# Graph network layers over 50000 nodes and 12500 edges

A Trainium2 kernel in raw Bass, and a series of changes to it. Each change is traced through the code, then its result is given.

Each engine runs its own instruction queue through the same staged walk over groups of 512 rows, 98 node groups and then 25 edge groups, with groups lagging each other by up to four steps. `run_pipeline`, `passes` and `node_passes` each unroll some steps with literal indices and put the others into hardware loops with two steps per turn. In the first pipeline the vector engine makes statistics and sums, gpsimd raises variances to a power and gathers or scatters rows, the tensor engine multiplies and transposes, the scalar engine applies activations, and the sync queue loads and stores. Many buffers have two slots chosen by `b`, while others such as `w["x1"]`, `nma` and `vin2` have one. Counting semaphores order reads and writes, and `ge` drops a wait only when its count is a Python integer that is not above 0.

## The inputs

The reference program's inputs, by name, type and shape:

~~~text
x: float32 [50000, 128]
src: int32 [12500]
dst: int32 [12500]
edge_attr_128: float32 [12500, 128]
edge_type_8: int32 [12500]
edge_weight: float32 [12500]
L0_gnn_g1: float32 [128]
L0_gnn_b1: float32 [128]
L0_gnn_g2: float32 [128]
L0_gnn_b2: float32 [128]
L0_gnn_eps_gin: float32 []
L0_gnn_Wg1: float32 [128, 128]
L0_gnn_bg1: float32 [128]
L0_gnn_Wg2: float32 [128, 128]
L0_gnn_bg2: float32 [128]
L0_gnn_Wf1: float32 [128, 512]
L0_gnn_bf1: float32 [512]
L0_gnn_Wf2: float32 [512, 128]
L0_gnn_bf2: float32 [128]
L1_gnn_eps: float32 [1]
L2_gnn_eps: float32 []
L2_gnn_W1: float32 [128, 128]
L2_gnn_b1: float32 [128]
L2_gnn_gamma: float32 [128]
L2_gnn_beta: float32 [128]
L2_gnn_W2: float32 [128, 128]
L2_gnn_b2: float32 [128]
L3_gnn_Wq: float32 [128, 128]
L3_gnn_bq: float32 [128]
L3_gnn_Wk: float32 [128, 128]
L3_gnn_bk: float32 [128]
L3_gnn_Wv: float32 [128, 128]
L3_gnn_bv: float32 [128]
L3_gnn_Wskip: float32 [128, 128]
L3_gnn_bskip: float32 [128]
~~~

## The kernel

This version passes the check below. Parts that the changes do not touch are left out, as marked.

~~~python
from contextlib import ExitStack
import concourse.bass as bass
from concourse import mybir
F32 = mybir.dt.float32
I32 = mybir.dt.int32
U8 = mybir.dt.uint8
ALU = mybir.AluOpType
ACT = mybir.ActivationFunctionType
P = 128
N = 50000
E = 12500
D = 128
DF = 4 * D
R = 4
G = P * R
NG = -(-N // G)
LAST = N - G
SEEN = (NG - 1) * G - LAST
EG = 25
EP = EG * G
ET = EG * R
FAR = 65536
LN_EPS = 1e-5
BN_EPS = 1e-5
SM_SCALE = float(D) ** -0.5
BIG = 1e30
MAP_P = 80
PC = 5
KC = 20
KW = EP // KC
PIPE = NG + EG
MAP_PUT, MAP_GET, PRE_GOT = 2, 12, 24
MAP_PAIRS = ET // PC // 2
# ... lines 34 to 43 left out
def build(nc, a):
    ctx = ExitStack()
    with ctx:
        def sb(name, shape, dt=F32):
            return ctx.enter_context(nc.sbuf_tensor(name, shape, dt))
        def pb(name, shape=(P, G)):
            return ctx.enter_context(nc.psum_tensor(name, list(shape), F32))
        def sem(name):
            return ctx.enter_context(nc.semaphore(name))
        def pair(name):
            return [sem(name + "0"), sem(name + "1")]
        def f(t):
            return t.rearrange("p r d -> p (r d)")
        xA = nc.dram_tensor("table_a", (N + EP, D), F32).ap()
        Y = nc.dram_tensor("table_y", (N + G, D), F32).ap()
        xB = nc.dram_tensor("table_b", (N, D), F32).ap()
        xC = nc.dram_tensor("table_c", (N + EP, D), F32).ap()
        xC_edges = nc.dram_tensor("table_c_edges", (EP, D), F32).ap()
        newest = nc.dram_tensor("newest", (N, 1), I32).ap()
        dst_tab = nc.dram_tensor("dst_sorted", (EP + 2,), I32).ap()
        src_tab = nc.dram_tensor("src_sorted", (EP,), I32).ap()
        perm_tab = nc.dram_tensor("edge_order", (EP,), I32).ap()
# ... lines 66 to 75 left out
        COLS = ["g1", "b1", "g2", "b2", "bg1", "L2b1", "gamma", "beta", "bq", "bk", "bv"]
# ... lines 77 to 100 left out
        X = sb("X", [P, ET, D])
        H = sb("H", [P, ET, D])
        HT = H[:].rearrange("p t d -> p (t d)")
# ... lines 104 to 142 left out
        def rows4(ap):
            return ap.rearrange("(p r) d -> p r d", r=R)
# ... lines 145 to 152 left out
        def ge(eng, s, v):
            if not (isinstance(v, int) and v <= 0):
                eng.wait_ge(s, v)
        def after_wait(eng):
            eng.sem_inc(waited, 1)
        def bcast(t):
            return t[:].unsqueeze(1).to_broadcast([P, R, D])
# ... lines 160 to 183 left out
        CONST = 16 * len(list(const_dmas()))
        POOL_CONST, ROWS_READY, SETUP_DVE = 15, 17, 25
        BN_COV, BN_QUAD, BN_VAR, BN_DONE = 5, 7, 11, 1
        def run_pipeline(fori, step):
            def peeled(first, end):
                for s in range(first, end):
                    at_stage = [Group((s - lag) // 2, (s - lag) % 2, "N" if s - lag < NG else "E")
                                if 0 <= s - lag < PIPE else None for lag in range(5)]
                    step(s // 2, s % 2, *at_stage)
            def looped(first, end, kind, work=None):
                if work is not None or kind == "E":
                    for k in range(2):
                        step(first, k, *(Group(first + (k - lag) // 2, (k - lag) % 2, kind) for lag in range(5)),
                             work=work)
                    first += 1
                with fori(first, end) as i:
                    for k in range(2):
                        step(i, k, *(Group(i + (k - lag) // 2, (k - lag) % 2, kind) for lag in range(5)),
                             work=work)
            peeled(0, 2 * MAP_PUT)
            looped(MAP_PUT, MAP_GET, "N", "put")
            looped(MAP_GET, MAP_GET + MAP_PAIRS, "N", "get")
            looped(MAP_GET + MAP_PAIRS, PRE_GOT, "N")
            looped(PRE_GOT, NG // 2 - 1, "N", "pre")
            for s in (NG - 2, NG - 1):
                step(s // 2, s % 2, *(Group((s - lag) // 2, (s - lag) % 2, "N") for lag in range(5)), work="pre")
            peeled(NG, NG + 4)
            looped((NG + 4) // 2, (PIPE - 1) // 2, "E")
            peeled(PIPE - 1, PIPE + 4)
        def passes(fori, kind, lags, step):
            count = NG if kind == "N" else EG
            def peeled(first, end):
                for s in range(first, end):
                    step(*(Group((s - lag) // 2, (s - lag) % 2, kind) if 0 <= s - lag < count else None
                           for lag in range(lags + 1)))
            first, last = (lags + 1) // 2 + 1, (count - 1) // 2
            peeled(0, 2 * first)
            with fori(first, last) as i:
                for k in range(2):
                    step(*(Group(i + (k - lag) // 2, (k - lag) % 2, kind) for lag in range(lags + 1)))
            peeled(2 * last, count + lags)
        def edge_groups(fori, step):
            passes(fori, "E", 1, step)
        def node_passes(fori, step):
            def peeled(first, end):
                for s in range(first, end):
                    step(*(Group((s - lag) // 2, (s - lag) % 2, "N") if 0 <= s - lag < NG else None
                           for lag in range(5)))
            def looped(first, last, own):
                with fori(first, last) as i:
                    for k in range(2):
                        qs = [Group(i + (k - lag) // 2, (k - lag) % 2, "N") for lag in range(5)]
                        qs[0].own = own
                        step(*qs)
            peeled(0, 6)
            looped(3, EG, True)
            looped(EG, NG // 2 - 1, False)
            peeled(NG - 2, NG + 4)
        def own_pair(p):
            return p.i < EG if isinstance(p.i, int) else p.own
        def tile(ap, q, r):
            return ap[:, span(q * R + r, 1), :].rearrange("p o d -> p (o d)")
        x_loaded = pair("x_loaded")
        attr_got = pair("attr_got")
        var = {n: sem("var_" + n) for n in "123s"}
# ... lines 249 to 275 left out
            def at(self, name, n):
                _, k, total = self.where[name]
                return total * (n - 1) + k if total > 1 else n
# ... lines 279 to 294 left out
        PAIRS_N = NG // 2
        block = ctx.enter_context(nc.Block())
        @block.sync
        def _(sp):
# ... lines 299 to 323 left out
            def step(i, k, fr, mi, ba, ta, od, work=None):
                if fr is not None and fr.kind == "N" and not (isinstance(fr.i, int) and fr.g == NG - 1):
                    load(Group(fr.i + (fr.b + 1) // 2, 1 - fr.b, "N"))
                if ta is not None:
                    sp.wait_ge(xA_made, ta.n)
                    if ta.kind == "N":
                        store_rows(sp, xA, ta, oA[:, ta.b]).then_inc(xA_stored[ta.b], 16)
                        sp.wait_ge(y_made, ta.n)
                        store_rows(sp, Y, ta, oB[:, ta.b]).then_inc(y_stored[ta.b], 16)
                    else:
                        sp.dma_start(edge4(xA[span(N + ta.j * G, G), :]), X[:, span(ta.j * R, R), :]).then_inc(xAe_stored[ta.b], 16)
                if work == "get":
                    c = 2 * (i - MAP_GET) + k
                    sp.wait_ge(map_got[k], 32 * PC * (i - MAP_GET + 1))
                    sp.dma_start(news_i[:, span(c * PC, PC)], newr[:, k, 0:PC]).then_inc(new_kept[k], 16)
                    sp.dma_start(newd_i[:, span(c * PC, PC)], newr[:, k, 8:8 + PC]).then_inc(new_kept[k], 16)
                if work == "pre":
                    sp.wait_ge(pre_got[k], 16 * R * (i - PRE_GOT + 1))
                    after_wait(sp)
                    sp.dma_start((X if k else H)[:, span((i - PRE_GOT) * R, R), :], gr[:, k]).then_inc(pre_kept[k], 16)
# ... lines 344 to 370 left out
            def q2_store(q, _):
                if q is not None:
                    sp.wait_ge(q2["x"], q2.at("x", q.n))
                    sp.dma_start(edge4(xC[span(N + q.g * G, G), :]), X[:, span(q.g * R, R), :]).then_inc(q2_stored[q.b], 16)
                    sp.dma_start(edge4(xC_edges[span(q.g * G, G), :]), X[:, span(q.g * R, R), :]).then_inc(q2_stored[q.b], 16)
            edge_groups(nc.sync.Fori, q2_store)
            def n2_load(p):
# ... lines 378 to 380 left out
                after_wait(sp)
                sp.dma_start(xin[:, p.b], rows4(xB[span(node_row(p), G), :])).then_inc(n2_loaded[p.b], 16)
            def n2_step(p, mi, ba, ta, la):
                if p is not None and not (isinstance(p.i, int) and p.g == NG - 1):
                    n2_load(Group(p.i + (p.b + 1) // 2, 1 - p.b, "N"))
                if ba is not None:
                    sp.wait_ge(n2["xc"], n2.at("xc", ba.n))
                    store_rows(sp, xC, ba, oA[:, ba.b]).then_inc(n2_cst[ba.b], 16)
                if la is not None:
                    sp.wait_ge(n2["o"], n2.at("o", la.n))
                    store_rows(sp, a["out"], la, s2b[:, la.b]).then_inc(n2_ost[la.b], 16)
                if p is not None and p.b == 0 and own_pair(p):
                    sp.wait_ge(own_got, 16 * R * (p.i + 1))
                    after_wait(sp)
                    sp.dma_start(X[:, span(p.i * R, R), :], gr[:, 0]).then_inc(own_kept, 16)
            n2_load(Group(0, 0, "N"))
            node_passes(nc.sync.Fori, n2_step)
            for b in range(2):
                sp.wait_ge(n2_ost[b], 16 * PAIRS_N)
                sp.wait_ge(l3_put[b], 16 * R * ((EG + 1 - b) // 2))
        @block.gpsimd
        def _(pool):
            POOL = nc.gpsimd
# ... lines 404 to 422 left out
            pool.wait_ge(setup_dve, SETUP_DVE)
            def inverse_root(out, in_):
                return POOL.tensor_tensor(out, in_, mhalf[:, 0:in_.shape[-1]], ALU.pow)
            def gather(dst, table, index, s):
                POOL.indirect_dma_start(dst, None, table, bass.IndirectOffsetOnAxis(ap=index, axis=0)).then_inc(s, 16)
            def indices(ring, lst, t, count, s, n):
                POOL.tensor_copy(ring[:, 0:count], lst[:, span(t, count)]).then_inc(s, 1)
                pool.wait_ge(s, n)
                after_wait(pool)
            def attr_gather(j, i, b):
                ge(pool, ta_done, j - 1)
                indices(ixr[:, b], perm_i, j * R, R, ix_attr, j + 1)
                for r in range(R):
                    gather(at[:, b, r, :], a["edge_attr_128"], ixr[:, b, r:r + 1], attr_got[b])
            def step(i, k, fr, mi, ba, ta, od, work=None):
                if fr is not None:
                    pool.wait_ge(var["1"], 3 * fr.n)
                    if fr.kind == "E":
                        pool.wait_ge(var["s"], 3 * (fr.j + 1))
                        ge(pool, xhs_made, fr.j)
                    ge(pool, xh1_made, fr.n - 1)
                    inverse_root(ro[:, 0:8 if fr.kind == "E" else 4], vinc[:, 0:8 if fr.kind == "E" else 4]).then_inc(powc, 1)
                if mi is not None:
                    pool.wait_ge(var["2"], 3 * mi.n)
                    ge(pool, xh2_made, mi.n - 1)
                    inverse_root(r2[:], vin2[:]).then_inc(pow2, 1)
                if work == "put":
                    c = 2 * (i - MAP_PUT) + k
                    ge(pool, map_put[k], 16 * PC * (i - MAP_PUT))
                    indices(ixr[:, k], skip_or_dst, c * PC, PC, ix_put, 2 * c + 1)
                    indices(ixs[:, k], pos_i, c * PC, PC, ix_put, 2 * c + 2)
                    for t in range(PC):
                        POOL.indirect_dma_start(newest, bass.IndirectOffsetOnAxis(ap=ixr[:, k, t:t + 1], axis=0),
                                                ixs[:, k, t:t + 1], None, bounds_check=N - 1,
                                                oob_is_err=False).then_inc(map_put[k], 16)
                if work == "get":
                    c = 2 * (i - MAP_GET) + k
                    for b in range(2):
                        pool.wait_ge(map_put[b], 16 * PC * MAP_PAIRS)
                    ge(pool, new_kept[k], 32 * (i - MAP_GET))
                    indices(ixr[:, k], src_i, c * PC, PC, ix_got, 2 * c + 1)
                    indices(ixs[:, k], dst_i, c * PC, PC, ix_got, 2 * c + 2)
                    for t in range(PC):
                        gather(newr[:, k, t:t + 1], newest, ixr[:, k, t:t + 1], map_got[k])
                        gather(newr[:, k, 8 + t:9 + t], newest, ixs[:, k, t:t + 1], map_got[k])
                if work == "pre":
                    ge(pool, pre_kept[k], 16 * (i - PRE_GOT))
                    indices(ixr[:, k], dst_i if k else src_i, (i - PRE_GOT) * R, R, ix_got,
                            4 * MAP_PAIRS + 2 * (i - PRE_GOT) + k + 1)
                    for r in range(R):
                        gather(gr[:, k, r, :], a["x"], ixr[:, k, r:r + 1], pre_got[k])
                if fr is not None and fr.kind == "E":
                    if isinstance(fr.i, int) and fr.j == 0:
                        attr_gather(0, NG // 2, 0)
                    if not (isinstance(fr.i, int) and fr.j == EG - 1):
                        attr_gather(fr.j + 1, fr.i + (fr.b + 1) // 2, 1 - fr.b)
                if ta is not None and ta.kind == "E":
                    for b in range(2):
                        pool.wait_ge(y_stored[b], 16 * PAIRS_N)
                    ge(pool, y_put[ta.b], 16 * R * (ta.i - NG // 2))
                    indices(ixs[:, ta.b], skip_or_dst, ta.j * R, R, ix_put, 2 * 2 * MAP_PAIRS + ta.j + 1)
                    pool.wait_ge(y_made, ta.n)
                    after_wait(pool)
                    for r in range(R):
                        POOL.indirect_dma_start(Y, bass.IndirectOffsetOnAxis(ap=ixs[:, ta.b, r:r + 1], axis=0),
                                                oB[:, ta.b, r, :], None, bounds_check=N - 1,
                                                oob_is_err=False).then_inc(y_put[ta.b], 16)
                if ba is not None:
                    pool.wait_ge(var["3"], 3 * ba.n)
                    ge(pool, xA_made, ba.n - 2)
                    ge(pool, y_made, ba.n - 2)
                    inverse_root(r3[:, ba.b], vin3[:]).then_inc(pow3, 1)
            run_pipeline(POOL.Fori, step)
            pool.wait_ge(xhs_made, EG)
            POOL.memset(later_mask, 1.0).then_inc(pool_const, 1)
            pool.wait_ge(pool_const, POOL_CONST + 1)
# ... lines 499 to 501 left out
            for b in range(2):
                pool.wait_ge(xA_stored[b], 16 * PAIRS_N)
                pool.wait_ge(xAe_stored[b], 16 * ((EG + 1 - b) // 2))
                pool.wait_ge(new_kept[b], 32 * MAP_PAIRS)
                pool.wait_ge(y_put[b], 16 * R * ((EG + 1 - b) // 2))
            def l1_step(q, before):
                if q is not None:
# ... lines 509 to 522 left out
            def nb_step(p, before):
                if p is not None:
                    pool.wait_ge(nb["var"], 3 * p.n)
                    ge(pool, nb["x"], nb.at("x", p.n - 2))
                    inverse_root(r3[:, p.b], vin_nb[p.b][:]).then_inc(nb["pw"], 1)
            passes(POOL.Fori, "N", 1, nb_step)
            for b in range(2):
# ... lines 530 to 541 left out
            pool.wait_ge(bns["dve"], BN_VAR)
            inverse_root(bn[:, 5:6], bn[:, 4:5]).then_inc(bns["pw"], 1)
            def q2_step(q, mi, ba):
                if mi is not None:
                    pool.wait_ge(q2["var"], 3 * mi.n)
                    ge(pool, q2["x"], q2.at("x", mi.n - 1))
                    inverse_root(r2[:], vin2[:]).then_inc(q2["pw"], 1)
            passes(POOL.Fori, "E", 2, q2_step)
            pool.wait_ge(setup_dve, SETUP_DVE + 3)
            for b in range(2):
                pool.wait_ge(q2_stored[b], 32 * ((EG + 1 - b) // 2))
            def n2_step(p, mi, ba, ta, la):
                if p is not None:
                    pool.wait_ge(n2_loaded[p.b], 16 * (p.i + 1))
                    ge(pool, n2["y"], n2.at("y", p.n - 2))
                    POOL.tensor_tensor(at[:, p.b], xin[:, p.b], xin[:, p.b], ALU.add).then_inc(n2["x2"], 1)
                if ba is not None:
                    pool.wait_ge(n2["xc"], n2.at("xc", ba.n))
                    ge(pool, n2["z"], n2.at("z", ba.n - 1))
                    POOL.tensor_tensor(w["xb"][:], oA[:, ba.b], bcast(bsr), ALU.add).then_inc(n2["xcb"], 1)
                if ta is not None:
                    pool.wait_ge(n2["var2"], 3 * ta.n)
                    ge(pool, n2["o"], n2.at("o", ta.n - 2))
                    inverse_root(r3[:, ta.b], vin3[:]).then_inc(n2["pw2"], 1)
                if p is not None and p.b == 0 and own_pair(p):
                    ge(pool, own_kept, 16 * p.i)
                    indices(ixr[:, 0], newd_edge, p.i * R, R, own_ix, p.i + 1)
                    for r in range(R):
                        gather(gr[:, 0, r, :], xC_edges, ixr[:, 0, r:r + 1], own_got)
                if mi is not None:
                    pool.wait_ge(n2["var"], 3 * mi.n)
                    ge(pool, n2["xc"], n2.at("xc", mi.n - 1))
                    inverse_root(r2[:], vin2[:]).then_inc(n2["pw"], 1)
            node_passes(POOL.Fori, n2_step)
            for b in range(2):
                pool.wait_ge(n2_cst[b], 16 * PAIRS_N)
                pool.wait_ge(n2_ost[b], 16 * PAIRS_N)
            def l3_step(q, mi, ba, ta):
                if q is not None:
                    ge(pool, l3["ts"], l3.at("ts", q.n - 2))
                    indices(ixr[:, q.b], news_i, q.g * R, R, l3["ix"], q.n)
                    for r in range(R):
                        gather(gr[:, q.b, r, :], xC, ixr[:, q.b, r:r + 1], l3_got[q.b])
                if ta is not None:
                    pool.wait_ge(l3["out"], l3.at("out", ta.n))
                    after_wait(pool)
                    ge(pool, l3_put[ta.b], 16 * R * ta.i)
                    indices(put_at[:, ta.b], skip_or_dst, ta.g * R, R, l3_ix_put, ta.n)
                    for r in range(R):
                        POOL.indirect_dma_start(
                            a["out"], bass.IndirectOffsetOnAxis(ap=put_at[:, ta.b, r:r + 1], axis=0),
                            oA[:, ta.b, r, :], None, bounds_check=N - 1,
                            oob_is_err=False).then_inc(l3_put[ta.b], 16)
                if ba is not None:
                    pool.wait_ge(l3["var"], 3 * ba.n)
                    ge(pool, l3["out"], l3.at("out", ba.n - 1))
                    inverse_root(r2[:], vin2[:]).then_inc(l3["pw"], 1)
            passes(POOL.Fori, "E", 3, l3_step)
        @block.tensor
        def _(pe):
# ... lines 602 to 621 left out
            mm.then_inc(setup_pe, 1)
            def step(i, k, fr, mi, ba, ta, od, work=None):
                def mm3(c):
                    if c == 0:
                        pe.wait_ge(n2_made, ba.n)
                    ge(pe, gelu_made, 4 * ba.g + c - 1)
                    pe.matmul(pm3[c % 2][:], Wf1[:, c * P:(c + 1) * P], f(w["n2"][:]), start=True,
                              stop=True).then_inc(mm3_done, 1)
                if mi is not None:
                    if mi.kind == "N":
                        pe.wait_ge(h_made, mi.n)
                    else:
                        pe.wait_ge(he_made, mi.j + 1)
                    ge(pe, r_made, mi.n - 1)
                    if isinstance(mi.i, int) and mi.g == 0:
                        pe.wait_ge(setup_dve, SETUP_DVE)
                    pe.matmul(pm1[:], Wg1[:], f(w["h"][:]), start=True, stop=True).then_inc(mm1_done, 1)
                if ba is not None:
                    mm3(0)
                    mm3(1)
                if mi is not None:
                    pe.wait_ge(r_made, mi.n)
                    ge(pe, x1_made, mi.n - 1)
                    rows_times(pm2, w["r"], Wg2[:]).then_inc(mm2_done, 1)
                if ba is not None:
                    mm3(2)
                    mm3(3)
                if fr is not None and fr.kind == "E":
                    pe.wait_ge(xhs_made, fr.j + 1)
                    pe.wait_ge(h_made, NG)
                    ge(pe, hraw_made, fr.j)
                    transposes(pT1, lambda r: w["xhs"][:, r, :]).then_inc(ts_done, 1)
                    pe.wait_ge(attr_got[fr.b], 16 * R * (fr.i - NG // 2 + 1))
                    pe.wait_ge(n2_made, fr.n - 2)
                    transposes(pT2, lambda r: at[:, fr.b, r, :]).then_inc(ta_done, 1)
                if fr is not None:
                    pe.wait_ge(xh1_made, fr.n)
                    if fr.kind == "N":
                        ge(pe, h_made, fr.n - 1)
                    else:
                        pe.wait_ge(ms_made, fr.j + 1)
                    transposes(pT1, lambda r: w["xh1"][:, r, :]).then_inc(t1_done, 1)
                if ba is not None:
                    pe.wait_ge(gelu_made, 4 * ba.n)
                    ge(pe, u_made, ba.n - 1)
                    for r in range(R):
                        for c in range(4):
                            mm = pe.matmul(pm4[:, r * D:(r + 1) * D], gT[:, c, r * P:(r + 1) * P], Wf2[:, c, :],
                                           start=(c == 0), stop=(c == 3))
                    mm.then_inc(mm4_done, 1)
                if mi is not None:
                    pe.wait_ge(xh2_made, mi.n)
                    ge(pe, n2_made, mi.n - 1)
                    if fr is not None and fr.kind == "E":
                        pe.wait_ge(ma_made, fr.j + 1)
                    transposes(pT2, lambda r: w["xh2"][:, r, :]).then_inc(t2_done, 1)
# ... lines 678 to 689 left out
            def nb_step(p, before):
                if before is not None:
                    pe.wait_ge(nb["m"], nb.at("m", before.n))
                    gram(pG, lambda r: oA[:, before.b, r, :], lambda r: gm[:, r, :]).then_inc(nb["gram"], 1)
# ... lines 694 to 785 left out
        def _(act):
            A = nc.scalar
# ... lines 788 to 794 left out
            def step(i, k, fr, mi, ba, ta, od, work=None):
                def gelu(c):
                    if c == 0:
                        ge(act, mm4_done, ba.n - 1)
                    act.wait_ge(mm3_done, 4 * ba.g + c + 1)
                    A.activation(gT[:, c, :], pm3[c % 2][:], ACT.Gelu, bias=bf1c[:, c:c + 1]).then_inc(gelu_made, 1)
                if mi is not None:
                    act.wait_ge(mm1_done, mi.n)
                    ge(act, mm2_done, mi.n - 1)
                    A.activation(f(w["r"][:]), pm1[:], ACT.Relu, bias=col["bg1"]).then_inc(r_made, 1)
                if ba is not None:
                    gelu(0)
                    gelu(1)
                if ta is not None:
                    act.wait_ge(nma_made, ta.n)
                    if ta.kind == "N":
                        ge(act, xA_stored[ta.b], 16 * ta.i)
                        out = lambda r: oA[:, ta.b, r, :]
                    else:
                        out = lambda r: tile(X, ta.j, r)
                    scale_rows(out, lambda r: ub[:, ta.b, r, :], lambda r: r3[:, ta.b, r:r + 1],
                               lambda r: nma[:, r:r + 1]).then_inc(xA_made, 1)
                if ba is not None:
                    gelu(2)
                    gelu(3)
                if fr is not None and fr.kind == "E":
                    act.wait_ge(ts_done, fr.j + 1)
                    ge(act, ma_made, fr.j)
                    A.activation(f(w["ms"][:]), pT1[:], ACT.Identity, bias=col["b1"], scale=col["g1"]).then_inc(ms_made, 1)
                if fr is not None:
                    act.wait_ge(t1_done, fr.n)
                    if fr.kind == "N":
                        ge(act, mm1_done, fr.n - 1)
                        A.activation(f(w["h"][:]), pT1[:], ACT.Identity, bias=b1s, scale=g1s).then_inc(h_made, 1)
                    else:
                        ge(act, he_made, fr.j)
                        A.activation(f(w["hraw"][:]), pT1[:], ACT.Identity, bias=b1s, scale=g1s).then_inc(hraw_made, 1)
                        act.wait_ge(ma_made, fr.j + 1)
                        ge(act, agg_made, fr.j)
                        A.activation(f(w["msg"][:]), f(w["ma"][:]), ACT.Relu).then_inc(msg_made, 1)
                if ta is not None:
                    act.wait_ge(nmb_made, 2 * ta.n)
                    if ta.kind == "N":
                        ge(act, y_stored[ta.b], 16 * ta.i)
                    else:
                        act.wait_ge(y_stored[ta.b], 16 * PAIRS_N)
                        ge(act, y_put[ta.b], 16 * R * (ta.i - NG // 2))
                    scale_rows(lambda r: oB[:, ta.b, r, :], lambda r: ub[:, ta.b, r, :],
                               lambda r: rb[:, r:r + 1], lambda r: nmb[:, r:r + 1]).then_inc(y_made, 1)
                if mi is not None:
                    act.wait_ge(t2_done, mi.n)
                    ge(act, mm3_done, 4 * (mi.n - 1))
                    A.activation(f(w["n2"][:]), pT2[:], ACT.Identity, bias=col["b2"], scale=col["g2"]).then_inc(n2_made, 1)
# ... lines 848 to 920 left out
            def l3_step(q, mi, ba, ta):
# ... lines 922 to 940 left out
                if mi is not None:
                    act.wait_ge(l3["e2"], l3.at("e2", mi.n))
                    ge(act, l3["den"], l3.at("den", mi.n - 1))
                    A.activation(f(w["xb"][:]), f(w["x1"][:]), ACT.Exp).then_inc(l3["c"], 1)
                    act.wait_ge(l3["lm"], l3.at("lm", mi.n))
                    A.activation(f(w["xc"][:]), f(w["xh2"][:]), ACT.Exp).then_inc(l3["p"], 1)
            passes(A.Fori, "E", 3, l3_step)
        @block.vector
        def _(dve):
            V = nc.vector
            def stats(src, k, s, n):
                for r in range(R):
                    last = V.bn_stats(stt[:, k, r, :], src(r))
                last.then_inc(s, 1)
                dve.wait_ge(s, 3 * n - 2)
                after_wait(dve)
                for r in range(R):
                    last = V.bn_aggr(mv[:, k, r, :], stt[:, k, r, :])
                last.then_inc(s, 1)
                dve.wait_ge(s, 3 * n - 1)
            def normalise(out, src, k, scale):
                for r in range(R):
                    last = V.tensor_scalar(out(r), src(r), mv[:, k, r, 0:1], scale[:, r:r + 1], ALU.subtract, ALU.mult)
                return last
            def variance(out, k):
                return V.tensor_scalar(out, mv[:, k, :, 1], LN_EPS, None, ALU.add)
            dve.wait_ge(const_loaded, CONST)
            V.tensor_scalar(one_eg, eps3[:, 0:1], 1.0, None, ALU.add).then_inc(setup_dve, 1)
            V.tensor_scalar(two_e1, eps3[:, 1:2], 2.0, None, ALU.add).then_inc(setup_dve, 1)
            V.tensor_scalar(one_e2, eps3[:, 2:3], 1.0, None, ALU.add).then_inc(setup_dve, 1)
            V.memset(zero_row[:], 0.0).then_inc(setup_dve, 1)
# ... lines 972 to 974 left out
            dve.wait_ge(setup_dve, 6)
            V.tensor_tensor(g1s, col["g1"], one_eg, ALU.mult).then_inc(setup_dve, 1)
            V.tensor_tensor(b1s, col["b1"], one_eg, ALU.mult).then_inc(setup_dve, 1)
            V.tensor_tensor(two_e1sq, two_e1, two_e1, ALU.mult).then_inc(setup_dve, 1)
            dve.wait_ge(tables_written, 16 * 14)
            V.tensor_copy(rows_f[:, 5, :], rows_i[:, 0, :]).then_inc(setup_dve, 1)
# ... lines 981 to 986 left out
            V.scalar_tensor_tensor(out=rows_f[:, 0, :], in0=rows_f[:, 4, :], scalar=float(FAR), in1=rows_f[:, 5, :],
                                   op0=ALU.mult, op1=ALU.add).then_inc(setup_dve, 1)
            V.tensor_scalar(rows_f[:, 1, :], rows_f[:, 5, :], float(N - 1), None, ALU.min).then_inc(setup_dve, 1)
            V.tensor_scalar(rows_f[:, 3, :], rows_f[:, 7, :], float(E - 1), None, ALU.min).then_inc(setup_dve, 1)
# ... lines 991 to 994 left out
            for t, c in ((skip_or_dst, 0), (dst_i, 1), (perm_i, 3)):
                V.tensor_copy(t[:], pm2[:, ET * c:ET * (c + 1)]).then_inc(setup_dve, 1)
            V.tensor_scalar(is_last[:], pm2[:, 4 * ET:5 * ET], -1.0, 1.0, ALU.mult, ALU.add).then_inc(setup_dve, 1)
            V.tensor_copy(src_f[:], pm2[:, 2 * ET:3 * ET]).then_inc(setup_dve, 1)
            V.tensor_scalar(src_i[:], pm2[:, 2 * ET:3 * ET], float(N - 1), None, ALU.min).then_inc(setup_dve, 1)
            dve.wait_ge(setup_dve, SETUP_DVE)
            for c in range(KC):
                dve.wait_ge(dstb_loaded[c % 2], 16 * (c // 2 + 1))
                V.tensor_tensor(keep[:, c * KW:(c + 1) * KW], dstb[c % 2][:, 1:KW + 1], dstb[c % 2][:, 0:KW],
                                ALU.is_equal).then_inc(keep_made, 1)
            dve.wait_ge(keep_made, KC)
            dve.wait_ge(pool_const, POOL_CONST)
            def step(i, k, fr, mi, ba, ta, od, work=None):
                if fr is not None:
                    if fr.kind == "N":
                        dve.wait_ge(x_loaded[fr.b], 16 * (fr.i + 1))
                        x, xall = (lambda r: xin[:, fr.b, r, :]), xin[:, fr.b]
                    else:
                        dve.wait_ge(pre_kept[0], 16 * EG)
                        dve.wait_ge(pre_kept[1], 16 * EG)
                        x, xall = (lambda r: tile(X, fr.j, r)), X[:, span(fr.j * R, R), :]
                        stats(lambda r: tile(H, fr.j, r), 3, var["s"], fr.j + 1)
                        variance(vinc[:, 4:8], 3).then_inc(var["s"], 1)
                    stats(x, 0, var["1"], fr.n)
                    variance(vinc[:, 0:4], 0).then_inc(var["1"], 1)
                if ta is not None:
                    dve.wait_ge(pow3, ta.n)
                    ge(dve, xA_made, ta.n - 1)
                    V.scalar_tensor_tensor(out=nma[:], in0=mv[:, 2, :, 0], scalar=-1.0, in1=r3[:, ta.b],
                                           op0=ALU.mult, op1=ALU.mult).then_inc(nma_made, 1)
                    ge(dve, y_made, ta.n - 1)
                    V.tensor_scalar(rb[:], r3[:, ta.b], two_e1, None, ALU.mult).then_inc(nmb_made, 1)
                    dve.wait_ge(nma_made, ta.n)
                    V.tensor_scalar(nmb[:], nma[:], two_e1, None, ALU.mult).then_inc(nmb_made, 1)
                if mi is not None:
                    dve.wait_ge(mm2_done, mi.n)
                    dve.wait_ge(xb_made, mi.n)
                    ge(dve, s_made, mi.n - 1)
                    V.tensor_tensor(f(w["x1"][:]), pm2[:], f(w["xb"][:]), ALU.add).then_inc(x1_made, 1)
                if fr is not None:
                    dve.wait_ge(powc, fr.n)
                    if fr.kind == "E":
                        ge(dve, ts_done, fr.j)
                        normalise(lambda r: w["xhs"][:, r, :], lambda r: tile(H, fr.j, r), 3, ro[:, 4:8]).then_inc(xhs_made, 1)
                    ge(dve, t1_done, fr.n - 1)
                    normalise(lambda r: w["xh1"][:, r, :], x, 0, ro[:, 0:4]).then_inc(xh1_made, 1)
                if mi is not None:
                    dve.wait_ge(x1_made, mi.n)
                    stats(lambda r: w["x1"][:, r, :], 1, var["2"], mi.n)
                    variance(vin2[:], 1).then_inc(var["2"], 1)
                    dve.wait_ge(xc_made, mi.n)
                    V.tensor_tensor(s2b[:, mi.b], w["xc"][:], w["x1"][:], ALU.add).then_inc(s_made, 1)
                if fr is not None:
                    ge(dve, x1_made, fr.n - 1)
                    V.tensor_tensor(w["xb"][:], xall, bcast(bg2r), ALU.add).then_inc(xb_made, 1)
                    ge(dve, s_made, fr.n - 1)
                    V.tensor_tensor(w["xc"][:], xall, bcast(bf2r), ALU.add).then_inc(xc_made, 1)
                if mi is not None:
                    dve.wait_ge(pow2, mi.n)
                    ge(dve, t2_done, mi.n - 1)
                    normalise(lambda r: w["xh2"][:, r, :], lambda r: w["x1"][:, r, :], 1, r2).then_inc(xh2_made, 1)
                if fr is not None and fr.kind == "E":
                    dve.wait_ge(ms_made, fr.j + 1)
# ... lines 1058 to 1060 left out
                if ba is not None:
                    dve.wait_ge(mm4_done, ba.n)
                    dve.wait_ge(s_made, ba.n)
                    V.tensor_tensor(f(ub[:, ba.b]), pm4[:], f(s2b[:, ba.b]), ALU.add).then_inc(u_made, 1)
                    dve.wait_ge(u_made, ba.n)
                    stats(lambda r: ub[:, ba.b, r, :], 2, var["3"], ba.n)
                    variance(vin3[:], 2).then_inc(var["3"], 1)
                if fr is not None and fr.kind == "E":
                    dve.wait_ge(msg_made, fr.j + 1)
# ... lines 1070 to 1075 left out
                    V.tensor_tensor_scan(f(agg[:]), keep[:, span(fr.j * G, G)], f(w["msg"][:]), first,
                                         ALU.mult, ALU.add).then_inc(agg_made, 1)
                    dve.wait_ge(agg_made, fr.j + 1)
                    dve.wait_ge(hraw_made, fr.j + 1)
# ... lines 1080 to 1082 left out
            def l1_step(q, before):
                if q is not None:
                    dve.wait_ge(l1_keys[q.b], 16 * (q.i + 1))
                    ge(dve, l1["sum"], l1.at("sum", q.n - 1))
                    for r in range(R):
                        last = V.tensor_scalar(gT[:, r, :], keys[:, q.b], src_f[:, span(q.g * R + r, 1)], None, ALU.is_equal)
                    last.then_inc(l1["same"], 1)
                    dve.wait_ge(l1["same"], l1.at("same", q.n))
                    for r in range(R):
                        last = V.tensor_tensor_reduce(out=l1_junk[r], in0=gT[:, r, :], in1=later_mask[:, r, :], scale=1.0,
                                                      scalar=0.0, op0=ALU.mult, op1=ALU.add, accum_out=sm[:, 0, r:r + 1])
                    last.then_inc(l1["count"], 1)
                    own = src_f[:, span(q.g * R, R)]
                    V.tensor_scalar(sm[:, 1, :], own, float(N), None, ALU.is_ge).then_inc(l1["far"], 1)
# ... lines 1097 to 1100 left out
                    dve.wait_ge(l1["away"], l1.at("away", q.n))
                    V.tensor_tensor(sm[:, 4, :], sm[:, 3, :], sm[:, 2, :], ALU.mult).then_inc(l1["mul"], 1)
                    dve.wait_ge(l1["mul"], l1.at("mul", q.n))
                    ge(dve, l1_added[q.b], 16 * R * q.i)
                    V.tensor_tensor(sums_at[:, q.b, 0:R], sm[:, 4, :], own, ALU.add).then_inc(l1["idx"], 1)
            dve.wait_ge(pool_const, POOL_CONST + 2)
            for b in range(2):
                dve.wait_ge(y_put[b], 16 * R * ((EG + 1 - b) // 2))
            edge_groups(V.Fori, l1_step)
            dve.wait_ge(open_loaded, 16 * NG)
            V.tensor_scalar(open_rows[:], open_i[:], float(N), None, ALU.is_lt).then_inc(setup_dve, 1)
            dve.wait_ge(setup_dve, SETUP_DVE + 1)
            V.tensor_scalar(open_rows[:, NG - 1, :], open_rows[:, NG - 1, :], fresh[:], None, ALU.mult).then_inc(setup_dve, 1)
            dve.wait_ge(l1["rows"], l1.at("rows", EG))
            for b in range(2):
                dve.wait_ge(l1_added[b], 16 * R * ((EG + 1 - b) // 2))
            def nb_step(p, before):
                if p is not None:
                    dve.wait_ge(nb_loaded[p.b], 16 * (p.i + 1))
                    stats(lambda r: xin[:, p.b, r, :], p.b, nb["var"], p.n)
                    variance(vin_nb[p.b][:], p.b).then_inc(nb["var"], 1)
                if before is not None:
                    dve.wait_ge(nb["pw"], nb.at("pw", before.n))
                    ge(dve, nb_stored[before.b], 16 * before.i)
                    ge(dve, nb["gram"], nb.at("gram", before.n - 2))
                    normalise(lambda r: oA[:, before.b, r, :], lambda r: xin[:, before.b, r, :], before.b, r3[:, before.b]).then_inc(nb["x"], 1)
            passes(V.Fori, "N", 1, nb_step)
            def scanned(q, s, n):
                agg, before = (w["f1"], w["f0"]) if q.b else (w["f0"], w["f1"])
                if isinstance(q.i, int) and q.g == 0:
                    first = 0.0
                else:
                    first = before[:, R - 1, D - 1:D]
                    dve.wait_ge(s["scan"], s.at("scan", n - 1))
                V.tensor_tensor_scan(f(agg[:]), keep[:, span(q.g * G, G)], pT1[:], first,
                                     ALU.mult, ALU.add).then_inc(s["scan"], 1)
            def l2_step(q, before):
                if q is not None:
# ... lines 1139 to 1149 left out
            for b in range(2):
                dve.wait_ge(new_kept[b], 32 * MAP_PAIRS)
            dve.wait_ge(l2["ix"], l2.at("ix", 2 * EG))
            V.tensor_scalar(newd_edge[:], newd_i[:], float(-N), 0.0, ALU.add, ALU.max).then_inc(setup_dve, 1)
            dve.wait_ge(l2["gram"], l2.at("gram", EG))
            dve.wait_ge(nb["gram"], NG)
            B, dn = bns["dve"], [0]
            def chain(ins):
# ... lines 1158 to 1182 left out
            V.tensor_tensor(bn_b, bn[:, 8:9], col["beta"], ALU.add).then_inc(bns["ready"], BN_DONE)
            dve.wait_ge(l2["x"], EG)
            def q2_step(q, mi, ba):
                if ba is not None:
                    dve.wait_ge(q2["pw"], q2.at("pw", ba.n))
                    normalise(lambda r: tile(X, ba.g, r), lambda r: ub[:, ba.b, r, :], 1, r2).then_inc(q2["x"], 1)
                if mi is not None:
                    dve.wait_ge(q2["rt"], q2.at("rt", mi.n))
                    V.scalar_tensor_tensor(out=ub[:, mi.b], in0=X[:, span(mi.g * R, R), :], scalar=2.0, in1=w["ms"][:],
                                           op0=ALU.mult, op1=ALU.add).then_inc(q2["y"], 1)
                    dve.wait_ge(q2["y"], q2.at("y", mi.n))
                    ge(dve, q2["x"], q2.at("x", mi.n - 1))
                    stats(lambda r: ub[:, mi.b, r, :], 1, q2["var"], mi.n)
                    variance(vin2[:], 1).then_inc(q2["var"], 1)
            passes(V.Fori, "E", 2, q2_step)
            def n2_step(p, mi, ba, ta, la):
# ... lines 1199 to 1292 left out
_INS = ["x", "src", "dst", "edge_attr_128", "L0_gnn_g1", "L0_gnn_b1", "L0_gnn_g2", "L0_gnn_b2", "L0_gnn_eps_gin",
# ... lines 1294 to 1297 left out
def kernel(**inputs):
# ... lines 1299 to 1304 left out
    for name in _INS:
# ... lines 1306 to 1308 left out
        args[name] = nc.dram_tensor(f"in_{name}_dram", v.shape, _mybir.dt.from_np(v.dtype), kind="ExternalInput").ap()
    args["out"] = nc.dram_tensor("out_dram", (N, D), F32, kind="ExternalOutput").ap()
# ... lines 1311 to 1314 left out
~~~

## The check

Each version is built for the chip and then run in the instruction-level simulator with its race detector on. The run must end, and the outputs must be finite and agree with the reference within bounds. A version can fail by a data race (a PSUM bank conflict among them), a semaphore race, a deadlock, NaN or inf, wrong values, a read of memory that it has not written, or a refusal by the build. The simulator fills memory that was never written with NaN and refuses most reads of bytes that still belong to an earlier tile.

## Change 1, to the kernel above

~~~diff
--- before.py
+++ after.py
@@ -576,12 +576,15 @@
             for b in range(2):
                 pool.wait_ge(n2_cst[b], 16 * PAIRS_N)
                 pool.wait_ge(n2_ost[b], 16 * PAIRS_N)
+            def l3_gather(q):
+                ge(pool, l3["ts"], l3.at("ts", q.n - 2))
+                indices(ixr[:, q.b], news_i, q.g * R, R, l3["ix"], q.n)
+                for r in range(R):
+                    gather(gr[:, q.b, r, :], xC, ixr[:, q.b, r:r + 1], l3_got[q.b])
+            l3_gather(Group(0, 0, "E"))
             def l3_step(q, mi, ba, ta):
-                if q is not None:
-                    ge(pool, l3["ts"], l3.at("ts", q.n - 2))
-                    indices(ixr[:, q.b], news_i, q.g * R, R, l3["ix"], q.n)
-                    for r in range(R):
-                        gather(gr[:, q.b, r, :], xC, ixr[:, q.b, r:r + 1], l3_got[q.b])
+                if q is not None and not (isinstance(q.i, int) and q.g == EG - 1):
+                    l3_gather(Group(q.i + (q.b + 1) // 2, 1 - q.b, "E"))
                 if ta is not None:
                     pool.wait_ge(l3["out"], l3.at("out", ta.n))
                     after_wait(pool)
@@ -1031,6 +1034,11 @@
                     dve.wait_ge(xb_made, mi.n)
                     ge(dve, s_made, mi.n - 1)
                     V.tensor_tensor(f(w["x1"][:]), pm2[:], f(w["xb"][:]), ALU.add).then_inc(x1_made, 1)
+                    dve.wait_ge(x1_made, mi.n)
+                    stats(lambda r: w["x1"][:, r, :], 1, var["2"], mi.n)
+                    variance(vin2[:], 1).then_inc(var["2"], 1)
+                    dve.wait_ge(xc_made, mi.n)
+                    V.tensor_tensor(s2b[:, mi.b], w["xc"][:], w["x1"][:], ALU.add).then_inc(s_made, 1)
                 if fr is not None:
                     dve.wait_ge(powc, fr.n)
                     if fr.kind == "E":
@@ -1115,15 +1123,15 @@
             for b in range(2):
                 dve.wait_ge(l1_added[b], 16 * R * ((EG + 1 - b) // 2))
             def nb_step(p, before):
-                if p is not None:
-                    dve.wait_ge(nb_loaded[p.b], 16 * (p.i + 1))
-                    stats(lambda r: xin[:, p.b, r, :], p.b, nb["var"], p.n)
-                    variance(vin_nb[p.b][:], p.b).then_inc(nb["var"], 1)
                 if before is not None:
                     dve.wait_ge(nb["pw"], nb.at("pw", before.n))
                     ge(dve, nb_stored[before.b], 16 * before.i)
                     ge(dve, nb["gram"], nb.at("gram", before.n - 2))
                     normalise(lambda r: oA[:, before.b, r, :], lambda r: xin[:, before.b, r, :], before.b, r3[:, before.b]).then_inc(nb["x"], 1)
+                if p is not None:
+                    dve.wait_ge(nb_loaded[p.b], 16 * (p.i + 1))
+                    stats(lambda r: xin[:, p.b, r, :], p.b, nb["var"], p.n)
+                    variance(vin_nb[p.b][:], p.b).then_inc(nb["var"], 1)
             passes(V.Fori, "N", 1, nb_step)
             def scanned(q, s, n):
                 agg, before = (w["f1"], w["f0"]) if q.b else (w["f0"], w["f1"])
~~~

The change issues each l3 gather one step ahead through `l3_gather`, adds `var["2"]` statistics and an `s2b` sum directly after `x1_made` in the vector `step`, and puts normalise before statistics in `nb_step`. Two things are to be checked: whether `var["2"]` and `s_made` rise per group exactly as their waits count, and whether `l3_gather`'s wait on `l3["ts"]` needs nothing the same queue issues later.

`stats` raises its semaphore after the four `bn_stats`, waits for `3 * n - 2`, raises it after `bn_aggr` and waits for `3 * n - 1`; `variance` adds the third count. The added lines do this for `var["2"]`, and the later block under `if mi is not None:` stays, so each group adds 6 to `var["2"]` and 2 to `s_made`.

In step 1, `mi.n` is 1. The first copy waits for 1 and then 2 correctly. After `xh1`, the second copy's `bn_stats` rewrite `stt[:, 1]`, but the wait for 1 already holds, so `bn_aggr` reads `stt` unordered. The Trainium skill's VectorE page says the drain does not make a same-engine read after write safe. Here the bytes are equal, but where `mi.n` is 2 the first copy starts at 6 against waits of 4 and 5, with the previous group's `stt` in place. The early `s_made` counts also loosen the guards of `xc` and `s2b`, later on the queue.

`l3_gather` comes only after `run_pipeline(POOL.Fori, step)`, long behind this read.

Verdict: it fails with a data race.

Result: the version failed with a data race.

~~~text
RaceCondition: Single-core race (core 0)
READ(stt) without proper synchronization with prior op WRITE(stt) which is DVE instruction #85, but this READ is only synchronized with DVE instructions through #78.
Prior Instruction I-9521 : DVE BNStats wait:S[x1_made]>=1 out=[dt.float32@stt_set+24:[[96, 128], [1, 6]]] in=[dt.float32@w_x1_set:[[512, 128], [1, 128]]] 
Current Instruction I-9527 : DVE BNStatsAggregate out=[dt.float32@mv_set+8:[[32, 128], [1, 2]]] in=[dt.float32@stt_set+24:[[96, 128], [1, 6]]] 
~~~

## Change 2, to the kernel above

~~~diff
--- before.py
+++ after.py
@@ -191,11 +191,6 @@
                                 if 0 <= s - lag < PIPE else None for lag in range(5)]
                     step(s // 2, s % 2, *at_stage)
             def looped(first, end, kind, work=None):
-                if work is not None or kind == "E":
-                    for k in range(2):
-                        step(first, k, *(Group(first + (k - lag) // 2, (k - lag) % 2, kind) for lag in range(5)),
-                             work=work)
-                    first += 1
                 with fori(first, end) as i:
                     for k in range(2):
                         step(i, k, *(Group(i + (k - lag) // 2, (k - lag) % 2, kind) for lag in range(5)),
@@ -216,7 +211,7 @@
                 for s in range(first, end):
                     step(*(Group((s - lag) // 2, (s - lag) % 2, kind) if 0 <= s - lag < count else None
                            for lag in range(lags + 1)))
-            first, last = (lags + 1) // 2 + 1, (count - 1) // 2
+            first, last = (lags + 1) // 2, (count - 1) // 2
             peeled(0, 2 * first)
             with fori(first, last) as i:
                 for k in range(2):
@@ -235,8 +230,8 @@
                         qs = [Group(i + (k - lag) // 2, (k - lag) % 2, "N") for lag in range(5)]
                         qs[0].own = own
                         step(*qs)
-            peeled(0, 6)
-            looped(3, EG, True)
+            peeled(0, 4)
+            looped(2, EG, True)
             looped(EG, NG // 2 - 1, False)
             peeled(NG - 2, NG + 4)
         def own_pair(p):
@@ -442,10 +437,6 @@
                         ge(pool, xhs_made, fr.j)
                     ge(pool, xh1_made, fr.n - 1)
                     inverse_root(ro[:, 0:8 if fr.kind == "E" else 4], vinc[:, 0:8 if fr.kind == "E" else 4]).then_inc(powc, 1)
-                if mi is not None:
-                    pool.wait_ge(var["2"], 3 * mi.n)
-                    ge(pool, xh2_made, mi.n - 1)
-                    inverse_root(r2[:], vin2[:]).then_inc(pow2, 1)
                 if work == "put":
                     c = 2 * (i - MAP_PUT) + k
                     ge(pool, map_put[k], 16 * PC * (i - MAP_PUT))
@@ -476,6 +467,10 @@
                         attr_gather(0, NG // 2, 0)
                     if not (isinstance(fr.i, int) and fr.j == EG - 1):
                         attr_gather(fr.j + 1, fr.i + (fr.b + 1) // 2, 1 - fr.b)
+                if mi is not None:
+                    pool.wait_ge(var["2"], 3 * mi.n)
+                    ge(pool, xh2_made, mi.n - 1)
+                    inverse_root(r2[:], vin2[:]).then_inc(pow2, 1)
                 if ta is not None and ta.kind == "E":
                     for b in range(2):
                         pool.wait_ge(y_stored[b], 16 * PAIRS_N)
@@ -1017,20 +1012,16 @@
                         variance(vinc[:, 4:8], 3).then_inc(var["s"], 1)
                     stats(x, 0, var["1"], fr.n)
                     variance(vinc[:, 0:4], 0).then_inc(var["1"], 1)
-                if ta is not None:
-                    dve.wait_ge(pow3, ta.n)
-                    ge(dve, xA_made, ta.n - 1)
-                    V.scalar_tensor_tensor(out=nma[:], in0=mv[:, 2, :, 0], scalar=-1.0, in1=r3[:, ta.b],
-                                           op0=ALU.mult, op1=ALU.mult).then_inc(nma_made, 1)
-                    ge(dve, y_made, ta.n - 1)
-                    V.tensor_scalar(rb[:], r3[:, ta.b], two_e1, None, ALU.mult).then_inc(nmb_made, 1)
-                    dve.wait_ge(nma_made, ta.n)
-                    V.tensor_scalar(nmb[:], nma[:], two_e1, None, ALU.mult).then_inc(nmb_made, 1)
                 if mi is not None:
                     dve.wait_ge(mm2_done, mi.n)
                     dve.wait_ge(xb_made, mi.n)
                     ge(dve, s_made, mi.n - 1)
                     V.tensor_tensor(f(w["x1"][:]), pm2[:], f(w["xb"][:]), ALU.add).then_inc(x1_made, 1)
+                    dve.wait_ge(x1_made, mi.n)
+                    stats(lambda r: w["x1"][:, r, :], 1, var["2"], mi.n)
+                    variance(vin2[:], 1).then_inc(var["2"], 1)
+                    dve.wait_ge(xc_made, mi.n)
+                    V.tensor_tensor(s2b[:, mi.b], w["xc"][:], w["x1"][:], ALU.add).then_inc(s_made, 1)
                 if fr is not None:
                     dve.wait_ge(powc, fr.n)
                     if fr.kind == "E":
@@ -1038,14 +1029,6 @@
                         normalise(lambda r: w["xhs"][:, r, :], lambda r: tile(H, fr.j, r), 3, ro[:, 4:8]).then_inc(xhs_made, 1)
                     ge(dve, t1_done, fr.n - 1)
                     normalise(lambda r: w["xh1"][:, r, :], x, 0, ro[:, 0:4]).then_inc(xh1_made, 1)
-                if mi is not None:
-                    dve.wait_ge(x1_made, mi.n)
-                    stats(lambda r: w["x1"][:, r, :], 1, var["2"], mi.n)
-                    variance(vin2[:], 1).then_inc(var["2"], 1)
-                    dve.wait_ge(xc_made, mi.n)
-                    V.tensor_tensor(s2b[:, mi.b], w["xc"][:], w["x1"][:], ALU.add).then_inc(s_made, 1)
-                if fr is not None:
-                    ge(dve, x1_made, fr.n - 1)
                     V.tensor_tensor(w["xb"][:], xall, bcast(bg2r), ALU.add).then_inc(xb_made, 1)
                     ge(dve, s_made, fr.n - 1)
                     V.tensor_tensor(w["xc"][:], xall, bcast(bf2r), ALU.add).then_inc(xc_made, 1)
~~~

The change shortens the peeled starts of the loops, moves the `pow2` root after the gathers, and rearranges the vector `step` around `x1`, `xb` and the `nma`/`rb`/`nmb` block. Two things are to be checked: whether each loop's first iteration waits for legal, reachable counts, and whether `nma_made` and `nmb_made` reach, for every group, the counts that the scalar engine awaits.

`peeled(0, 2 * MAP_PUT)` covers steps 0 to 3 with literal indices, and the first loop starts at step 4, where `16 * PC * (i - MAP_PUT)` is 0. The break comes in step 3, so no shortened loop is reached.

The vector `step` loses its `ta` block. `dve.wait_ge(nma_made, ta.n)` inside that block counts one increment per group, so its `.then_inc(nma_made, 1)` was the whole supply. The lines added to the vector `step` raise only `var["2"]`, `waited` (in `stats`) and `s_made`.

In step 3, `ba` is group 1 and `ta` is group 0. The scalar queue issues `gelu(0)` and `gelu(1)`, bringing `gelu_made` to 6, then stops at `act.wait_ge(nma_made, ta.n)`, 0 against 1. `gelu(2)` and `gelu(3)` stand behind it. The tensor queue passes `mm3(3)`, which needs 6, and stops at `pe.wait_ge(gelu_made, 4 * ba.n)`, which needs 8. So `mm4_done` stays 1, the vector queue stops at `dve.wait_ge(mm4_done, ba.n)`, which needs 2, and gpsimd waits for `var["3"]` at 6 while it holds 3. The sync queue waits for `xA_made`. Nothing can move.

Verdict: it deadlocks.

Result: the version deadlocked.

~~~text
DeadlockException: Deadlock detected!
simulate(): machine quiescent with 12 timeline(s) still parked — deadlock:
  The program has branches, so an instruction said to be still to come may never run.
  Core 0: ACT is stuck at I-5712 (Activation, kernel.py:788): nma_made (Sem117) is 0 and must be >= 1. Nothing found on this core adds to it.
  Core 0: DVE is stuck at I-7920 (EventSemaphore, just before kernel.py:1047): mm4_done (Sem141) is 1 and must be >= 2. PE I-3343 (Matmult, kernel.py:664) would add 1, but comes 16 instructions after I-3327, where PE is stuck; 19 more instructions would add to it.
  Core 0: PL is stuck at I-1195 (TensorTensor, kernel.py:420): var_3 (Sem115) is 3 and must be >= 6. DVE I-7926 (BNStats, kernel.py:948) would add 1, but comes 5 instructions after I-7920, where DVE is stuck; 59 more instructions would add to it.
[cut]
~~~

## Change 3, to the kernel above

~~~diff
--- before.py
+++ after.py
@@ -191,11 +191,6 @@
                                 if 0 <= s - lag < PIPE else None for lag in range(5)]
                     step(s // 2, s % 2, *at_stage)
             def looped(first, end, kind, work=None):
-                if work is not None or kind == "E":
-                    for k in range(2):
-                        step(first, k, *(Group(first + (k - lag) // 2, (k - lag) % 2, kind) for lag in range(5)),
-                             work=work)
-                    first += 1
                 with fori(first, end) as i:
                     for k in range(2):
                         step(i, k, *(Group(i + (k - lag) // 2, (k - lag) % 2, kind) for lag in range(5)),
~~~

The change removes from `looped` in `run_pipeline` the separately unrolled first pair, so loops with `work` or of kind "E" start inside `fori`. Two things are to be checked: whether waits such as those on `map_put`, `new_kept` and `pre_kept` hold correct counts when `i` is the loop's first value, and whether every group needing a literal `j` test is still reached in `peeled`.

`MAP_PUT, MAP_GET, PRE_GOT = 2, 12, 24` still open the loops at the same pairs, so the steps and their order are unchanged; only the first pair's index becomes a loop value. `ge` drops only Python integers, so waits of 0 are now issued: `map_put[k]` at i = 2, `new_kept[k]` at 12, `pre_kept[k]` at 24. Each holds at once, and no earlier pair of that stage has used slot `k`. The next pairs await 80 (five scatters of 16), 32 (two copies) and 16 (one copy). At i = 2, k = 0, `ta` is group 1, so `16 * ta.i` is 0, and `ba.n - 2` is 1. At i = 51, `y_put[1]` is awaited at 64 · (49 − 49) = 0. These counts are not negative.

With `NG` 98, `EG` 25 and `PIPE` 123, `fr.j == 0` falls in step 98, inside `peeled(NG, NG + 4)`, and `fr.j == EG - 1` in step 122, inside `peeled(PIPE - 1, PIPE + 4)`. The edge loop covers steps 102 to 121, j 4 to 23, and gathers j + 1 up to 24. Both tests keep literal indices.

Verdict: it passes the check.

Result: the version passed the check.
